# Retention, routed expert layer, cross-attention and ternary feed-forward over 2048 tokens

A Trainium2 kernel in raw Bass, and a series of changes to it. Each change is traced through the code, then its result is given.

The kernel runs in phases over 2048 tokens held in `x_all`, working on pairs of 128-token tiles (`NP` is 8 pairs) and, in the expert phase, on pairs of experts. Each engine has its own instruction stream, and `run_steps` unrolls a software pipeline on it: in step t a stage with lag L is called for item t - L, in the order of the list. Counting semaphores, awaited through `hold`, order the engines; most two-slot buffers are indexed by `c % 2`. In the last phase gpsimd gathers expert rows and computes reciprocal deviations, the vector engine combines, normalises and scales, the scalar engine copies, exponentiates and quantises, and the tensor engine multiplies. PSUM bank 4 is shared there by `x2t`, `pt` and `xqt`, and banks 0 and 1 by `project(0, t)` and `down`.

## The inputs

The reference program's inputs, by name, type and shape:

~~~text
x: float32 [32, 64, 256]
ctx_2048: float32 [32, 64, 256]
mask_BxS2_bk0: bool [32, 64]
g_xattn: float32 [2]
g_ffn: float32 [2]
L0_xattn_Wh: float32 [2, 128, 128]
L0_xattn_wg_w: float32 [256, 256]
L0_xattn_wo_w: float32 [256, 256]
L0_xattn_gn_gamma: float32 [256]
L0_xattn_gn_beta: float32 [256]
L0_ffn_gate_w: float32 [32, 256]
L0_ffn_bias_corr: float32 [32]
L0_ffn_up_w: float32 [32, 128, 256]
L0_ffn_down_w: float32 [32, 256, 128]
L0_ffn_shared_up_w: float32 [512, 256]
L0_ffn_shared_down_w: float32 [256, 512]
L1_ffn_w_gate: float32 [1024, 256]
L1_ffn_w_up: float32 [1024, 256]
L1_ffn_w_down: float32 [256, 1024]
L1_ffn_ln_weight: float32 [1024]
~~~

## The kernel

This version passes the check below. Parts that the changes do not touch are left out, as marked.

~~~python
from contextlib import ExitStack
import concourse.bass as bass
import numpy as np
from concourse import mybir
F32 = mybir.dt.float32
F16 = mybir.dt.float16
BF16 = mybir.dt.bfloat16
U32 = mybir.dt.uint32
I32 = mybir.dt.int32
U8 = mybir.dt.uint8
ALU = mybir.AluOpType
ACT = mybir.ActivationFunctionType
AX = mybir.AxisListType
P = 128
B, S, D = 32, 64, 256
T = B * S
NT = T // P
NP = NT // 2
K = D // P
H, HD = 2, 128
E, G, TOPG, TOPK, CAP = 32, 8, 4, 4, 128
HS = 512
NHS = HS // P
I = 1024
NI = I // P
NG = E // 2
ROUTE_SCALE = 2.5
GN_EPS, LN_EPS, RMS_EPS, Q_EPS = 1e-3, 1e-5, 1e-6, 1e-5
ROUND = 1.5 * 2.0 ** 23
ROUND_LOW = float(np.float16(1536.0).view(np.int16))
ROUND_16 = ROUND + ROUND_LOW
NEG = -1.6e31
SM_SCALE = 1.0 / 16.0
RA, RA_MASK = 25, 22
RA_STARTS = (0, 1, 2, 6, 7, 9, 11, 12, 13, 14, 15, 17, 19, 20, 21, 23, 24)
RB = 17
RB_STARTS = (0, 2, 4, 6)
class Item:
    def __init__(self, c, j=None):
        self.c, self.j, self.slot = c, j, c % 2
    def at(self, per=1, plus=0):
        if self.j is None:
            return self.c * per + plus
        assert self.c * per + plus >= 0
        return self.j * (2 * per) + (self.c * per + plus)
    def below(self, n):
        return self.j is None and self.c < n
def run_steps(eng, n, stages):
    top = max(lag for lag, _ in stages)
    first = top + 2
    turns = 0
    def step(t):
        for lag, stage in stages:
            if 0 <= t - lag < n:
                stage(Item(t - lag), (t - lag) % 2)
    for t in range(first):
        step(t)
    if turns:
        with eng.Fori(0, turns) as j:
            for k in range(2):
                for lag, stage in stages:
                    stage(Item(first + k - lag, j), (first + k - lag) % 2)
    for t in range(first + 2 * turns, n + top):
        step(t)
def slot_free(done, i, per=1):
    return [] if i.below(2) else [(done, i.at(per, -per))]
def free(done, i, per=1, plus=0):
    return [] if i.below(1) else [(done, i.at(per, plus))]
def landed(i, s):
    return i.at(8, 16 - 8 * s)
def landed_before(done, i, s):
    return [] if i.below(2) else [(done, i.at(8, -8 * s))]
def build(nc, a, out):
    with ExitStack() as ctx:
        def sb(name, shape, dt=F32):
            return ctx.enter_context(nc.sbuf_tensor(name, shape, dt))
        def sem(name):
            return ctx.enter_context(nc.semaphore(name))
        psum = ctx.enter_context(nc.psum_tensor("psum", [P, 8, 512], F32))
        xn_dram = nc.dram_tensor("xn_dram", (T, D), F32, kind="Internal").ap()
        ye_dram = nc.dram_tensor("ye_dram", (E * CAP, D), F32, kind="Internal").ap()
# ... lines 82 to 165 left out
        dst = sb("dst", [P, 2, TOPK])
        ck = sb("ck", [P, 8, P], F16)
        te = gram[:, 0, :].bitcast(F16).rearrange("p (t n) -> p t n", t=2)
        idxf = sb("idxf", [P, E])
        tix = sb("tix", [P, 2, 2], I32)
# ... lines 171 to 174 left out
        hr = zr
        h2T = tr
        yr = rh[:, :, 0:2 * D].rearrange("p s (t d) -> p s t d", t=2)
        smx = sb("smx", [P, 2, 2])
# ... lines 179 to 182 left out
        prt = sb("prt", [P, 2, 2])
        pT = rh[:, 1, 0:4 * P].rearrange("p (s m) -> p s m", s=2)
        x3n = zr
        ident16 = sb("ident16", [P, P], F16)
        q_up, q_down = sb("q_up", [P, 1]), sb("q_down", [P, 1])
        amx = sb("amx", [P, 2, 2])
        qc = sb("qc", [P, 2, 2])
        qs = sb("qs", [P, 2, 2])
        cgu = sb("cgu", [P, 2, 2, 2])
        xq = tr
        xq16 = tr[:, :, :, :].bitcast(F16).rearrange("p s t (d w) -> p s t d w", w=2)
        xqT = rh[:, 0, 4 * P:8 * P].bitcast(BF16).rearrange("p (s k t) -> p s k t", s=2, k=K)
        upf = upT[:, :, :, :].rearrange("p e k h -> p (e k h)")
        sg = upf[:, 0:2048].rearrange("p (t i) -> p t i", t=2)
        hh = upf[:, 2048:6144].rearrange("p (s t i) -> p s t i", s=2, t=2)
        sqj = upf[:, 6144:7168]
        lnw = upf[:, 7168:8192]
        dnf = dnT[:, :, :].rearrange("p e d -> p (e d)")
        hw = dnf[:, 2048:6144].rearrange("p (s t i) -> p s t i", s=2, t=2)
        hq = dnf[:, 6144:8192].rearrange("p (t i) -> p t i", t=2)
        hq16 = dnf[:, 6144:8192].bitcast(F16).rearrange("p (t i w) -> p t i w", t=2, w=2)
        hqT = dnf[:, 0:1024].bitcast(BF16).rearrange("p (t i) -> p t i", t=2)
        mnegb = shup[0:2, :, :].rearrange("p k n -> p (k n)").bitcast(BF16).rearrange("p (n a m) -> p n a m", n=NT, a=2)
        sst = sb("sst", [P, 2, 2])
        msq = sb("msq", [P, 2, 2])
        rq = sb("rq", [P, 2, 2])
        ham = sb("ham", [P, 2, 2])
        hs1 = sb("hs1", [P, 2, 5, 2])
        c_in = sem("consts_in")
        c_x = [sem(f"x_in{i}") for i in range(2)]
# ... lines 213 to 245 left out
        c4 = [sem(f"combined{t}") for t in range(2)]
        rs4, xn4 = sem("x2_rstd"), sem("x2_normed")
        t4, xT4, sc4, mx4, ex4 = sem("x2_transposed"), sem("x2T_copied"), sem("scores4"), sem("scores_max"), sem("exp_done")
        pt4, pc4, ro4, x34 = sem("p_transposed"), sem("pT_copied"), sem("read_out"), sem("x3_stats")
# ... lines 250 to 261 left out
        def hold(eng, *waits):
            waits = [(s, v) for s, v in waits if not isinstance(v, int) or v > 0]
            if eng.engine in wait_values and any(not isinstance(v, int) for _, v in waits):
                regs = iter(wait_values[eng.engine])
                values = []
                for _, v in waits:
                    if not isinstance(v, int):
                        reg = next(regs)
                        eng.reg_mov(reg, v)
                        v = reg
                    values.append(v)
                eng.wait_ge(half_ok, 1)
                waits = [(s, v) for (s, _), v in zip(waits, values)]
            for s, v in waits:
                eng.wait_ge(s, v)
        def tiles(i, n=2):
            return bass.ds(i.at(2), n)
        def tok(i):
            return bass.ds(i.at(2 * P), 2 * P)
        def xt(i, t):
            return x_all[:, bass.ds(i.at(2, t), 1), :].rearrange("p a d -> p (a d)")
        def bank(b, *shape):
            v = psum[:, b, :]
            if len(shape) == 2:
                return v.rearrange("p (a b) -> p a b", a=shape[0])
            return v
        block = ctx.enter_context(nc.Block())
        @block.sync
        def _(sp):
            for name, t in (("whT", whT), ("wh", wh)):
                sp.dma_start(t[:, :, :], a[name]).then_inc(c_in, 16)
            sp.dma_start(ident[:, :], a["c_ident"]).then_inc(c_in, 16)
            sp.dma_start(dn[:, :, :], a["c_dn"]).then_inc(c_in, 16)
            xv = a["x"].rearrange("(n p) d -> p n d", p=P)
            cv = a["ctx"].rearrange("(n p) d -> p n d", p=P)
            ctv = a["ctxT"].rearrange("(k p) t -> p k t", p=P)
            for i in range(2):
                sp.dma_start(x_all[:, tiles(Item(i)), :], xv[:, tiles(Item(i)), :]).then_inc(c_x[i], 16)
            with sp.Fori(0, (NP - 2) // 2) as j:
                for k in range(2):
                    i = Item(2 + k, j)
                    hold(sp, (c_x[k], i.at(8, -8 * k)))
                    sp.dma_start(x_all[:, tiles(i), :], xv[:, tiles(i), :]).then_inc(c_x[k], 16)
            sp.wait_ge(v1, NP // 2)
            for name, t in (("wg", wg), ("wo", wo), ("gateT", gateT), ("shup", shup), ("shdn", shdn), ("gnp", gnp)):
                sp.dma_start(t[:, :, :], a[name]).then_inc(c_w2, 16)
            for name, t in (("c_tri", tri), ("c_iota_c", iota_c), ("c_iota_e", iota_e), ("c_tokid", tokid)):
                sp.dma_start(t[:, :], a[name]).then_inc(c_w2, 16)
            sp.dma_start(biasc[:, :], a["bias"].to_broadcast([P, E])).then_inc(c_w2, 16)
            sp.wait_ge(v1, NP)
            sp.dma_start(upT[:, :, :, :], a["upT"]).then_inc(c_w3, 16)
            sp.dma_start(dnT[:, :, :], a["dnT"]).then_inc(c_w3, 16)
            sp.dma_start(ctx_all[:, :, :], cv).then_inc(c_ctx, 16)
            sp.dma_start(ctxT_all[:, :, :], ctv).then_inc(c_ctx, 16)
            xnv = xn_dram.rearrange("(n p) d -> p n d", p=P)
            def store_xn(i, s):
                hold(sp, (xn2, i.at(2, 2)))
                sp.dma_start(xnv[:, tiles(i), :], xn[:, s, :, :]).then_inc(xnst[s], 16)
            run_steps(sp, NP - 1, [(0, store_xn)])
            sp.wait_ge(o2, NP)
            sp.wait_ge(w2, NP)
            for n, name in enumerate(("w_gate", "w_up", "w_down")):
                sp.dma_start(wraw[:, n, :], a[name]).then_inc(c_w4, 16)
            store_xn(Item(NP - 1), (NP - 1) % 2)
            yev = ye_dram.rearrange("(e c) d -> c e d", c=CAP)
            def store_ye(i, s):
                hold(sp, (yc3, i.at(1, 1)))
                sp.dma_start(yev[:, tiles(i), :], yr[:, s, :, :]).then_inc(yst[s], 16)
            run_steps(sp, NG, [(0, store_ye)])
            sp.wait_ge(yc3, NG)
            sp.dma_start(lnw, a["lnw"].to_broadcast([P, I])).then_inc(c_lnw, 16)
            ov = out.rearrange("(n p) d -> p n d", p=P)
            def store_out(i, s):
                hold(sp, (fo[0], i.c + 1), (fo[1], i.c + 1))
                sp.dma_start(ov[:, tiles(i), :], x_all[:, tiles(i), :]).then_inc(ost[s], 16)
            run_steps(sp, NP, [(0, store_out)])
            for s in range(2):
                sp.wait_ge(ost[s], 16 * NP // 2)
        @block.gpsimd
        def _(pl):
            pl.memset(mhalf[:, :], -0.5).then_inc(half_ok, 1)
            pl.dma_start(gates[:, :], a["gates"].to_broadcast([P, 4])).then_inc(gates_in, 16)
            pl.dma_start(msk[:, :, :], a["mask"]).then_inc(mask_in, 16)
            pl.memset(ones[:, :], 1.0)
            pl.memset(onesf[:, :], 1.0)
            pl.memset(mround[:, :], -ROUND)
            pl.memset(mone[:, :], -1.0)
            pl.memset(q_up[:, :], ROUND_16)
            pl.memset(q_down[:, :], -1536.0)
            pl.memset(mcum[:, :], 0.0)
            pl.memset(idxf[:, :], 0.0)
            pl.memset(bda[:, :, :], 0.0)
            pl.memset(sel[:, :], 1.0).then_inc(half_ok, 1)
            pl.wait_ge(half_ok, 2)
            pl.affine_select(out=sel[:, :], in_=sel[:, :], compare_op=ALU.is_ge, fill=0.0, base=0,
                             pattern=[[1, P]], channel_multiplier=-S).then_inc(half_ok, 1)
            pl.wait_ge(half_ok, 3)
            pl.affine_select(out=sel[:, :], in_=sel[:, :], compare_op=ALU.is_ge, fill=0.0, base=S - 1,
                             pattern=[[-1, P]], channel_multiplier=S).then_inc(half_ok, 1)
            def rstd_shift(stats, val, mvb, veb, rsb, sh, eps, done):
                def stage(i, s):
                    hold(pl, (stats, val(i)))
                    pl.tensor_scalar(veb[:, s, :], mvb[:, s, :, 1], eps, None, ALU.add).then_inc(done, 1)
                    pl.tensor_scalar(sh[:, s, :], mvb[:, s, :, 0], -1.0, None, ALU.mult).then_inc(done, 1)
                    hold(pl, (done, i.at(4, 1)))
                    pl.tensor_tensor(rsb[:, s, :], veb[:, s, :], mhalf[:, 0:2], ALU.pow).then_inc(done, 1)
                    hold(pl, (done, i.at(4, 3)))
                    pl.tensor_tensor(sh[:, s, :], sh[:, s, :], rsb[:, s, :], ALU.mult).then_inc(done, 1)
                return stage
            def rstd(stats, val, mvb, veb, rsb, eps, done):
                def stage(i, s):
                    hold(pl, (stats, val(i)))
                    pl.tensor_scalar(veb[:, s, :], mvb[:, s, :, 1], eps, None, ALU.add).then_inc(done, 1)
                    hold(pl, (done, i.at(2, 1)))
                    pl.tensor_tensor(rsb[:, s, :], veb[:, s, :], mhalf[:, 0:2], ALU.pow).then_inc(done, 1)
                return stage
            run_steps(pl, NP, [(0, rstd(st1, lambda i: i.at(4, 4), mv, ve, rs, LN_EPS, rs1))])
            def route_weights(i, s):
                hold(pl, (ra, i.at(RA, RA)), *free(rb, i, RB))
                pl.tensor_scalar(wden[:, :, :], wden[:, :, :], 1e-20, None, ALU.add).then_inc(wns, 1)
                hold(pl, (wns, i.at(4, 1)))
                pl.tensor_tensor(wrec[:, :, 0], wden[:, :, 0], mone[:, :], ALU.pow).then_inc(wns, 1)
# ... lines 384 to 389 left out
            run_steps(pl, NP, [
                (3, route_weights), (0, rstd_shift(sto, lambda i: i.at(4, 4), mv, ve, rs, sh, GN_EPS, rso)),
                (1, rstd_shift(x2, lambda i: i.at(5, 5), mvx, vex, rsx, shx, LN_EPS, rs2))])
            pl.wait_ge(su2, NP)
            pl.wait_ge(mask_in, 16)
            for b in range(2):
                ins = pl.tensor_scalar(mnegb[:, :, b, :], msk8[:, :, :], -1.0, -NEG, ALU.add, ALU.mult)
            ins.then_inc(mk, 1)
            pl.wait_ge(mk, 1)
# ... lines 399 to 403 left out
                def stage(i, s):
                    hold(pl, (tixs[e], i.at(1, 1)), *slot_free(t3[e], i))
                    pl.indirect_dma_start(out=xe[:, s, e, :], out_offset=None, in_=xn_dram[:, :],
                                          in_offset=bass.IndirectOffsetOnAxis(ap=tix[:, s, e:e + 1], axis=0),
                                          bounds_check=T - 1, oob_is_err=False).then_inc(xg[2 * s + e], 16)
# ... lines 409 to 411 left out
            for s in range(2):
                pl.wait_ge(yst[s], 16 * NG // 2)
            def rows(t, part):
                def stage(i, s):
                    hold(pl, (c4[t], 6 * (i.c - 2) + 4))
                    for k in range(2 * part, 2 * part + 2):
                        pl.indirect_dma_start(
                            out=gath[:, s, t * TOPK + k, :], out_offset=None, in_=ye_dram[:, :],
                            in_offset=bass.IndirectOffsetOnAxis(ap=dst_all[:, 2 * i.c + t, k:k + 1], axis=0),
                            bounds_check=E * CAP - 1, oob_is_err=False).then_inc(gin[s][t], 16)
                return stage
            def x2_rstd(i, s):
                hold(pl, (c4[0], 6 * (i.c + 1)), (c4[1], 6 * (i.c + 1)))
                rstd_shift(c4[1], lambda i: 6 * (i.c + 1), mv, ve, rs, sh, LN_EPS, rs4)(i, s)
            def h_rstd(i, s):
                n = i.c
                hold(pl, (ssd[0], n + 1), (ssd[1], n + 1), (hsd, 5 * (n - 1)))
                pl.tensor_scalar(msq[:, s, :], sst[:, s, :], 1.0 / I, RMS_EPS, ALU.mult, ALU.add).then_inc(hss, 1)
                hold(pl, (hss, 2 * n + 1))
                pl.tensor_tensor(rq[:, s, :], msq[:, s, :], mhalf[:, 0:2], ALU.pow).then_inc(hss, 1)
            pl.wait_ge(rb, RB * NP)
            run_steps(pl, NP, [
                (5, h_rstd), (3, rstd(x34, lambda i: i.at(8, 8), mvx, vex, rsx, LN_EPS, rs5)), (1, rows(1, 0)),
                (1, rows(1, 1)), (0, rows(0, 0)), (0, rows(0, 1)), (1, x2_rstd)])
        @block.scalar
        def _(act):
            def copy_to(dst_ap, src, done, func=ACT.Copy, **kw):
                return act.activation(dst_ap, src, func, **kw).then_inc(done, 1)
            ring = a["ctxT"].rearrange("(k p) t -> p k t", p=P)
            def load_ring(i, s):
                hold(act, *slot_free(s1, i))
                act.dma_start(cring[:, s, :, :], ring[:, :, tok(i)]).then_inc(c_cr[s], 16)
            load_ring(Item(0), 0)
# ... lines 445 to 449 left out
            def p1_v(i, s):
                hold(act, (v1, i.at(1, 1)))
                copy_to(v_all[:, tiles(i), :], bank(1, 2, D), vc1)
            def p1_t(i, s):
                hold(act, (t1, i.at(1, 1)))
                copy_to(xhT_all[:, :, tok(i)], bank(2, K, 2 * P), xhT1)
            def load_ring_next(i, s):
                if not i.below(2):
                    load_ring(i, s)
            load_ring(Item(1), 1)
            run_steps(act, NP, [(2, p1_v), (0, load_ring_next), (0, p1_t)])
            def normalise(rsem, src, s, rsb, sh, done, dest, i, *waits):
                hold(act, (rsem, i.at(4, 4)), *waits)
                for t in range(2):
                    act.activation(dest[:, s, t, :], src(t), ACT.Identity, scale=rsb[:, s, t:t + 1],
                                   bias=sh[:, s, t:t + 1]).then_inc(done, 1)
            def z(i, s):
                normalise(rso, lambda t: bank(0, 2, D)[:, t, :], s, rs, sh, z2, zr, i, *slot_free(zt2, i))
            def xn_(i, s):
                normalise(rs2, lambda t: xt(i, t), s, rsx, shx, xn2, xn, i, *slot_free(t2, i),
                          *landed_before(xnst[s], i, s))
            def affine(i, s):
                hold(act, (zt2, i.at(1, 1)), *slot_free(wy2, i))
                for k in range(K):
                    ins = act.activation(tr[:, s, k, :], bank(2, K, 2 * P)[:, k, :], ACT.Identity,
                                         scale=gnp[:, 0, k:k + 1], bias=gnp[:, 1, k:k + 1])
                ins.then_inc(aff, 1)
            def copy_xnT(i, s):
                hold(act, (t2, i.at(1, 1)), *slot_free(su2, i))
                copy_to(xnT[:, s, :, :], bank(2, K, 2 * P), xnT2)
            def tanh_logits(i, s):
                hold(act, (lg2, i.at(1, 1)), *free(ra, i, RA))
                copy_to(lgt[:, :], bank(5)[:, 0:2 * E], lt2, ACT.Tanh, scale=0.5)
            def relu_shared(i, s):
                hold(act, (su2, i.at(1, 1)), *slot_free(sd2, i))
                copy_to(rh[:, s, :].rearrange("p (b n) -> p b n", b=2), psum[:, 6:8, :], rl2, ACT.Relu)
            def square_shared(i, s):
                hold(act, (rl2, i.at(1, 1)))
                copy_to(rh[:, s, :], rh[:, s, :], sq2, ACT.Square)
# ... lines 489 to 492 left out
                def stage(i, s):
                    hold(act, *slot_free(t3[e], i))
                    act.activation(tix[:, s, e:e + 1], idxf[:, bass.ds(i.at(2, e), 1)], ACT.Copy).then_inc(tixs[e], 1)
                return stage
            def copy_xeT(i, s):
                hold(act, (t3[0], i.at(1, 1)), (t3[1], i.at(1, 1)), *slot_free(u3, i))
                copy_to(xeT[:, s, :, :], bank(2, K, 2 * P), xeT3)
# ... lines 500 to 506 left out
            run_steps(act, NG, [(0, token_index(0)), (4, square_h), (2, copy_xeT), (0, token_index(1))])
            def x2n(i, s):
                normalise(rs4, lambda t: xt(i, t), s, rs, sh, xn4, xn, i, (t4, i.c - 1))
            def copy_x2T(i, s):
                hold(act, (t4, i.c + 1), (sc4, i.c - 1))
                copy_to(xnT[:, s, :, :], bank(4, K, 2 * P), xT4)
            def exps(i, s):
                hold(act, (mx4, 2 * (i.c + 1)), (pt4, i.c - 1))
                for t in range(2):
                    ins = act.activation(pexp[:, s, t, :], bank(5)[:, t * P:(t + 1) * P], ACT.Exp, scale=SM_SCALE,
                                         bias=nmx[:, s, t:t + 1], accum_out=psumr[:, s, t:t + 1])
                ins.then_inc(ex4, 1)
            def copy_pT(i, s):
                hold(act, (pt4, i.c + 1), (ro4, i.c - 1))
                copy_to(pT[:, s, :], bank(4)[:, 0:2 * P], pc4, ACT.Identity, scale=tg[:, 1:2])
            def copy_xqT(i, s):
                hold(act, (t5, i.c + 1), (gu[1], i.c - 1), (ga[1], i.c - 1))
                copy_to(xqT[:, s, :, :], bank(4, K, 2 * P), qT5, ACT.Identity, bias=q_down[:, :])
            def silu(t):
                def stage(i, s):
                    hold(act, (ga[t], i.c + 1), (hd[t], i.c))
                    act.activation(sg[:, t, :].rearrange("p (b n) -> p b n", b=2), psum[:, 0:2, :], ACT.Silu,
                                   scale=cgu[:, s, 0, t:t + 1]).then_inc(sl[t], 1)
                return stage
            def sumsq(t):
                def stage(i, s):
                    hold(act, (hd[t], i.c + 1), (ssd[1 - t], i.c + (0 if t == 0 else 1)), (hss, 2 * (i.c - 1)))
                    act.activation(sqj, hh[:, s, t, :], ACT.Square, accum_out=sst[:, s, t:t + 1]).then_inc(ssd[t], 1)
                return stage
            def hquant(t):
                def stage(i, s):
                    hold(act, (hsd, 5 * (i.c + 1)), (hwd[t], 2 * (i.c + 1)), (ht, 4 * i.c - 2 + 2 * t))
                    copy_to(hq[:, t, :], hw[:, s, t, :], hqd[t], ACT.Identity, scale=hs1[:, s, 3, t:t + 1],
                            bias=q_up[:, :])
                return stage
            def copy_hqT(c):
                t, b = divmod(c, 2)
                def stage(i, s):
                    hold(act, (ht, 4 * i.c + c + 1), (dwn[t], i.c))
                    copy_to(hqT[:, t, b * 512:(b + 1) * 512], bank(7), hc, ACT.Identity, bias=q_down[:, :])
                return stage
            def load_table(func, n):
                def stage(i, s):
                    hold(act, (tbl, 2 * i.c + n))
                    act.activation(table[:, :], mround[:, :], func).then_inc(tbl, 1)
                return stage
            run_steps(act, NP, [
                (5, copy_hqT(2)), (3, silu(1)), (1, copy_x2T), (5, copy_hqT(3)), (4, hquant(0)), (4, hquant(1)),
                (1, load_table(ACT.Exp, 0)), (1, exps), (2, copy_xqT), (4, copy_hqT(0)), (3, sumsq(0)), (1, copy_pT),
                (4, copy_hqT(1)), (1, load_table(ACT.Silu, 1)), (2, silu(0)), (3, sumsq(1)), (0, x2n)])
        @block.tensor
        def _(pe):
            def mm_(o, l, r, first=True, last=True):
                return pe.matmul(o, l, r, start=first, stop=last, skip_group_check=True)
            pe.wait_ge(half_ok, 4)
            pe.wait_ge(c_in, 16 * 4)
            for h in range(H):
                ins = mm_(bank(0)[:, h * HD:(h + 1) * HD], whT[:, h, :], whT[:, h, :])
            ins.then_inc(gram_ps, 1)
# ... lines 566 to 678 left out
            def p3_t(e):
                def stage(i, s):
                    hold(pe, (xg[2 * s + e], landed(i, s)), *free(xeT3, i))
                    for k in range(K):
                        ins = pe.transpose(bank(2, K, 2 * P)[:, k, e * P:(e + 1) * P],
                                           xe[:, s, e, k * P:(k + 1) * P], ident[:, :])
                    ins.then_inc(t3[e], 1)
                return stage
# ... lines 687 to 702 left out
                    w = dnT[:, bass.ds(i.at(2, e), 1), :]
                    ins = mm_(bank(s, 2, D)[:, e, :], h2T[:, s, 0, e * P:(e + 1) * P],
                              w.rearrange("p a d -> p (a d)"))
                ins.then_inc(yd3, 1)
            pe.wait_ge(wq_a, 3)
            mm_(bank(6)[:, 0:3], onesf[:, :], wabs[:, 0:3]).then_inc(wq_s, 1)
            pe.wait_ge(c_w3, 32)
            run_steps(pe, NG, [(0, p3_t(0)), (2, p3_ht), (0, p3_t(1)), (1, p3_u), (2, p3_d)])
            def x2t(i, s):
                hold(pe, (xn4, 2 * (i.c + 1)), (pc4, i.c))
                for t in range(2):
                    for k in range(K):
                        ins = pe.transpose(bank(4, K, 2 * P)[:, k, t * P:(t + 1) * P],
                                           xn[:, s, t, k * P:(k + 1) * P], ident[:, :])
                ins.then_inc(t4, 1)
            def score(i, s):
                hold(pe, (xT4, i.c + 1), (ex4, i.c))
                for t in range(2):
                    o = bank(5)[:, t * P:(t + 1) * P]
                    mm_(o, sel[:, :], mnegb[:, bass.ds(2 * i.c + t, 1), :, :].rearrange("p n a m -> p (n a m)"),
                        True, False)
                    for k in range(K):
                        ins = mm_(o, xnT[:, s, k, t * P:(t + 1) * P],
                                  ctxT_all[:, k, bass.ds(2 * i.c * P + t * P, P)], False, k == K - 1)
                ins.then_inc(sc4, 1)
            def pt(i, s):
                hold(pe, (ex4, i.c + 1), (xT4, i.c + 1), (qT5, i.c))
                for t in range(2):
                    ins = pe.transpose(bank(4)[:, t * P:(t + 1) * P], pexp[:, s, t, :], ident[:, :])
                ins.then_inc(pt4, 1)
            def read(i, s):
                hold(pe, (pc4, i.c + 1), (x34, 8 * i.c - 4))
                for t in range(2):
                    ins = mm_(bank(6, 2, D)[:, t, :], pT[:, s, t * P:(t + 1) * P],
                              ctx_all[:, bass.ds(2 * i.c + t, 1), :].rearrange("p a d -> p (a d)"))
                ins.then_inc(ro4, 1)
            def xqt(i, s):
                hold(pe, (q5, 2 * (i.c + 1)), (xT4, min(i.c + 2, NP)), (pc4, i.c + 1))
                for t in range(2):
                    for k in range(K):
                        ins = mm_(bank(4, K, 2 * P)[:, k, t * P:(t + 1) * P],
                                  xq16[:, s, t, k * P:(k + 1) * P, 0], ident16[:, :])
                ins.then_inc(t5, 1)
            def project(w, t, *before):
                def stage(i, s):
                    hold(pe, (qT5, i.c + 1), *[(b[0], min(i.c + b[1], NP)) for b in before])
                    for b in range(2):
                        for k in range(K):
                            ins = mm_(psum[:, 2 * w + b, :], xqT[:, s, k, t * P:(t + 1) * P],
                                      q_w[:, w, k * I + b * 512:k * I + (b + 1) * 512], k == 0, k == K - 1)
                    ins.then_inc((gu if w else ga)[t], 1)
                return stage
            def hqt(c):
                t, b = divmod(c, 2)
                def stage(i, s):
                    hold(pe, (hqd[t], i.c + 1), (hc, 4 * i.c + c))
                    for n in range(4):
                        ins = mm_(bank(7)[:, n * P:(n + 1) * P],
                                  hq16[:, t, (4 * b + n) * P:(4 * b + n + 1) * P, 0], ident16[:, :])
                    ins.then_inc(ht, 1)
                return stage
            def down(t, *before):
                def stage(i, s):
                    hold(pe, (hc, 4 * i.c + 2 * t + 2), (fo[t], i.c), *[(b[0], min(i.c + b[1], NP)) for b in before])
                    for c in range(NI):
                        ins = mm_(bank(t)[:, 0:D], hqT[:, t, c * P:(c + 1) * P],
                                  q_w[:, 2, c * D:(c + 1) * D], c == 0, c == NI - 1)
                    ins.then_inc(dwn[t], 1)
                return stage
            pe.wait_ge(c_ctx, 32)
            pe.wait_ge(mk, 2)
            pe.wait_ge(wqs, 3 * NG)
            pe.wait_ge(id16, 1)
            run_steps(pe, NP, [
                (4, hqt(1)), (2, project(0, 0, (sl[1], 0), (fo[0], -2), (fo[1], -2))), (1, read), (4, hqt(2)),
                (2, project(1, 0, (hd[1], 0))), (2, project(0, 1, (sl[0], 1))), (0, x2t), (4, hqt(3)),
                (4, down(0, (sl[1], 3))), (0, score), (4, down(1, (sl[1], 3))), (3, hqt(0)), (1, xqt),
                (2, project(1, 1, (hd[0], 1))), (0, pt)])
        @block.vector
        def _(dve):
            class Chain:
                def __init__(self, s_, i, per, n=0):
                    self.s, self.i, self.per, self.n = s_, i, per, n
                def __call__(self, ins):
                    self.n += 1
                    return ins.then_inc(self.s, 1)
                def sync(self, but=0):
                    hold(dve, (self.s, self.i.at(self.per, self.n - but)))
                def end(self):
                    assert self.n == self.per, (self.n, self.per)
            def stats(c, src, s, bnb, mvb):
                for t in range(2):
                    c(dve.bn_stats(bnb[:, s, t, :], src(t)))
                for t in range(2):
                    c.sync(1 - t)
                    c(dve.bn_aggr(mvb[:, s, t, :], bnb[:, s, t, :]))
            dve.wait_ge(half_ok, 1)
            def p1_stats(i, s):
                n16 = landed(i, s)
                hold(dve, (c_x[s], n16))
                c = Chain(st1, i, 4)
                stats(c, lambda t: xt(i, t), s, bn, mv)
                c.end()
            def normalise(rsem, src, s, i, mvb, rsb, done, dest, *waits):
                hold(dve, (rsem, i.at(2, 2)), *waits)
                for t in range(2):
                    dve.tensor_scalar(dest[:, s, t, :], src(t), mvb[:, s, t, 0:1], rsb[:, s, t:t + 1],
                                      ALU.subtract, ALU.mult).then_inc(done, 1)
            def xtile(i):
                return lambda t: xt(i, t)
            def p1_norm(i, s):
                normalise(rs1, xtile(i), s, i, mv, rs, xh1, xn, (st1, i.at(4, 4)), *slot_free(t1, i))
            def p1_pt(i, s):
                hold(dve, (pt1, i.at(1, 1)), *slot_free(s1, i))
                dve.tensor_copy(ptr[:, s, :, :], bank(0, H, 2 * P)).then_inc(ptc1, 1)
# ... lines 818 to 851 left out
            def shared(i, s):
                hold(dve, (sd2, i.at(1, 1)))
                dve.scalar_tensor_tensor(x_all[:, tiles(i), :], bank(4, 2, D), tg[:, 2:3], x_all[:, tiles(i), :],
                                         ALU.mult, ALU.add).then_inc(sa2, 1)
            def route_a(part):
                def stage(i, s):
# ... lines 858 to 943 left out
            def add_slots(i, s):
                hold(dve, (ix2, i.at(1, 1)), *free(ia2, i))
                dve.tensor_tensor(idxf[:, :], bank(1)[:, 2 * E:3 * E], idxf[:, :], ALU.add).then_inc(ia2, 1)
            dve.wait_ge(c_w2, 16 * 11)
            dve.wait_ge(tg_ok, 1)
# ... lines 949 to 957 left out
            def copy_y(i, s):
                st = landed_before(yst[s], i, s)
                hold(dve, (yd3, i.at(1, 1)), *st)
                dve.tensor_copy(yr[:, s, :, :], bank(s, 2, D)).then_inc(yc3, 1)
            dve.tensor_copy(ident16[:, :], ident[:, :]).then_inc(id16, 1)
            dve.wait_ge(wq_s, 1)
            dve.tensor_scalar(wmean[:, :], bank(6)[:, 0:3], 1.0 / (I * D), Q_EPS, ALU.mult, ALU.max).then_inc(wq_r, 1)
# ... lines 965 to 968 left out
            def ternary(i, s):
# ... lines 970 to 974 left out
                c.sync()
                c(dve.tensor_scalar(v, v, ROUND, ROUND + 1.0, ALU.add, ALU.min))
                c.sync()
                c(dve.tensor_scalar(q_w[:, :, cols], v, ROUND - 1.0, ROUND, ALU.max, ALU.subtract))
                c.end()
            run_steps(dve, NG, [(1, ternary), (3, copy_y), (1, relu_h)])
            def combine(t):
                def stage(i, s):
                    c = Chain(c4[t], i, 6)
                    hold(dve, (gin[s][t], 16 * TOPK * (i.c // 2 + 1)))
                    for k in range(TOPK):
                        if k > 0:
                            c.sync()
                        w = wk_all[:, bass.ds(2 * i.c + t, 1), k:k + 1].rearrange("p a b -> p (a b)")
                        c(dve.scalar_tensor_tensor(xt(i, t), gath[:, s, t * TOPK + k, :], w, xt(i, t),
                                                   ALU.mult, ALU.add))
                    c.sync()
                    c(dve.bn_stats(bn[:, s, t, :], xt(i, t)))
                    c.sync()
                    c(dve.bn_aggr(mv[:, s, t, :], bn[:, s, t, :]))
                    c.end()
                return stage
            def smax(i, s):
                hold(dve, (sc4, i.at(1, 1)), *slot_free(x34, i, 8))
                dve.tensor_reduce(smx[:, s, :], bank(5)[:, 0:2 * P].rearrange("p (t m) -> p t m", t=2), AX.X, ALU.max)\
                   .then_inc(mx4, 1)
                hold(dve, (mx4, i.at(2, 1)))
                dve.tensor_scalar(nmx[:, s, :], smx[:, s, :], -SM_SCALE, None, ALU.mult).then_inc(mx4, 1)
            def x3(i, s):
                hold(dve, (ex4, i.at(1, 1)))
                c = Chain(x34, i, 8)
                c(dve.reciprocal(prec[:, s, :], psumr[:, s, :]))
                c.sync()
                c(dve.scalar_tensor_tensor(prt[:, s, :], smx[:, s, :], NEG / 2, prec[:, s, :], ALU.is_gt, ALU.mult))
                c.sync()
                hold(dve, (ro4, i.at(1, 1)))
                for t in range(2):
                    c(dve.scalar_tensor_tensor(xt(i, t), bank(6, 2, D)[:, t, :], prt[:, s, t:t + 1], xt(i, t),
                                               ALU.mult, ALU.add))
                c.sync()
                stats(c, xtile(i), s, bnx, mvx)
                c.end()
            def x3_norm(i, s):
                hold(dve, (rs5, 2 * (i.c + 1)), (x34, 8 * (i.c + 1)))
                for t in range(2):
                    dve.tensor_scalar(x3n[:, s, t, :], xt(i, t), mvx[:, s, t, 0:1], rsx[:, s, t:t + 1],
                                      ALU.subtract, ALU.mult).then_inc(xn5, 1)
            def x3_absmax(i, s):
                hold(dve, (xn5, 2 * (i.c + 1)))
                dve.tensor_reduce(amx[:, s, :], x3n[:, s, :, :], AX.X, ALU.max, apply_absolute_value=True)\
                   .then_inc(qa5, 1)
            def x_scale(i, s):
                hold(dve, (qa5, i.c + 1))
                c = Chain(xsc, i, 3)
                c(dve.tensor_scalar(qc[:, s, :], amx[:, s, :], Q_EPS, 1.0 / 127.0, ALU.max, ALU.mult))
                c.sync()
                c(dve.reciprocal(qs[:, s, :], qc[:, s, :]))
                c(dve.tensor_tensor(cgu[:, s, :, :], qc[:, s, None, :].to_broadcast([P, 2, 2]),
                                    wmean[:, 0:2, None].to_broadcast([P, 2, 2]), ALU.mult))
                c.end()
            def x3_quant(i, s):
                hold(dve, (xsc, i.at(3, 3)), *slot_free(t5, i))
                for t in range(2):
                    dve.tensor_scalar(xq[:, s, t, :], x3n[:, s, t, :], qs[:, s, t:t + 1], ROUND_16, ALU.mult, ALU.add)\
                       .then_inc(q5, 1)
            def h_(t):
                def stage(i, s):
                    hold(dve, (gu[t], i.c + 1), (sl[t], i.c + 1), (ssd[t], i.c - 1))
                    dve.scalar_tensor_tensor(hh[:, s, t, :].rearrange("p (b n) -> p b n", b=2), psum[:, 2:4, :],
                                             cgu[:, s, 1, t:t + 1], sg[:, t, :].rearrange("p (b n) -> p b n", b=2),
                                             ALU.mult, ALU.mult).then_inc(hd[t], 1)
                return stage
            def hw_(t):
                def stage(i, s):
                    hold(dve, (hd[t], i.c + 1), (hqd[t], i.c - 1))
                    dve.tensor_tensor(hw[:, s, t, :], hh[:, s, t, :], lnw[:, :], ALU.mult).then_inc(hwd[t], 1)
                    hold(dve, (hwd[t], 2 * i.c + 1))
                    dve.tensor_reduce(ham[:, s, t:t + 1], hw[:, s, t, :], AX.X, ALU.max, apply_absolute_value=True)\
                       .then_inc(hwd[t], 1)
                return stage
            def hscale(i, s):
                hold(dve, (hss, 2 * (i.c + 1)), (hwd[0], 2 * (i.c + 1)), (hwd[1], 2 * (i.c + 1)),
                     (hqd[0], i.c - 1), (hqd[1], i.c - 1))
# ... lines 1058 to 1066 left out
                c.end()
            def final(t):
                def stage(i, s):
                    hold(dve, (dwn[t], i.c + 1), (hsd, 5 * (i.c + 1)))
                    dve.scalar_tensor_tensor(xt(i, t), bank(t)[:, 0:D], hs1[:, s, 4, t:t + 1], xt(i, t),
                                             ALU.mult, ALU.add).then_inc(fo[t], 1)
                return stage
            dve.wait_ge(c_lnw, 16)
            run_steps(dve, NP, [
                (4, hw_(1)), (2, x3), (3, h_(0)), (4, hscale), (0, combine(0)), (2, x3_norm), (2, x3_absmax),
                (2, x_scale), (1, smax), (2, x3_quant), (3, hw_(0)), (5, final(0)), (5, final(1)), (3, h_(1)),
                (0, combine(1))])
def decay_masks():
    gam = (1.0 - 2.0 ** (-5.0 - np.arange(H, dtype=np.float32))).astype(np.float32)
    idx = np.arange(S, dtype=np.float32)
    expo = idx[None, :] - idx[:, None]
    d = np.where(expo[None] <= 0, gam[:, None, None] ** np.minimum(expo, 0)[None], np.float32(0)).astype(np.float32)
    d = d / np.sqrt(d.sum(axis=-1))[:, None, :]
    return np.ascontiguousarray((d / np.sqrt(np.float32(HD))).astype(np.float32).transpose(1, 0, 2))
def kernel(**inputs):
    import concourse.bacc as _bacc
    import ml_dtypes
    from concourse.bass_utils import run_bass_kernel_spmd as _run
    v = {k: np.asarray(w) for k, w in inputs.items()}
    def cont(w):
        return np.ascontiguousarray(w)
    def blocks(w, rows=P):
        return cont(w.reshape(-1, rows, w.shape[-1]).transpose(1, 0, 2))
    feeds = {
        "x": cont(v["x"].reshape(T, D)),
        "ctx": cont(v["ctx_2048"].reshape(T, D)),
        "ctxT": cont(v["ctx_2048"].reshape(T, D).T),
        "mask": cont(v["mask_BxS2_bk0"].reshape(NT, 2, S).transpose(1, 0, 2)).view(np.int32),
        "gates": cont(np.concatenate([v["g_xattn"], v["g_ffn"]])[None]),
        "wh": cont(v["L0_xattn_Wh"].transpose(1, 0, 2)),
        "whT": cont(v["L0_xattn_Wh"].transpose(2, 0, 1)),
        "wg": blocks(v["L0_xattn_wg_w"]),
        "wo": blocks(v["L0_xattn_wo_w"]),
        "gnp": cont(np.stack([v["L0_xattn_gn_gamma"].reshape(K, P), v["L0_xattn_gn_beta"].reshape(K, P)])
                    .transpose(2, 0, 1)),
        "gateT": blocks(cont(v["L0_ffn_gate_w"].T)),
# ... lines 1108 to 1115 left out
        "lnw": cont(v["L1_ffn_ln_weight"][None]),
        "c_ident": np.eye(P, dtype=np.float32),
        "c_dn": decay_masks(),
        "c_tri": np.triu(np.ones((P, P), np.float32), 1).astype(ml_dtypes.bfloat16),
        "c_iota_c": np.tile(np.arange(P, dtype=np.float16), (P, 1)),
        "c_iota_e": np.tile(np.arange(E, dtype=np.float32), (P, 1)),
        "c_tokid": (np.arange(NT)[None, :] * P + np.arange(P)[:, None]).astype(np.float32),
    }
    nc = _bacc.Bacc("TRN2", target_bir_lowering=False, num_devices=1)
    arrays, aps = {}, {}
    for name, w in feeds.items():
        arrays[f"in_{name}_dram"] = w
        aps[name] = nc.dram_tensor(f"in_{name}_dram", w.shape, mybir.dt.from_np(w.dtype), kind="ExternalInput").ap()
    out = nc.dram_tensor("out_0_dram", (T, D), F32, kind="ExternalOutput").ap()
# ... lines 1130 to 1133 left out
~~~

## The check

Each version is built for the chip and then run in the instruction-level simulator with its race detector on. The run must end, and the outputs must be finite and agree with the reference within bounds. A version can fail by a data race (a PSUM bank conflict among them), a semaphore race, a deadlock, NaN or inf, wrong values, a read of memory that it has not written, or a refusal by the build. The simulator fills memory that was never written with NaN and refuses most reads of bytes that still belong to an earlier tile.

## Change 1, to the kernel above

~~~diff
--- before.py
+++ after.py
@@ -774,10 +774,10 @@
             pe.wait_ge(wqs, 3 * NG)
             pe.wait_ge(id16, 1)
             run_steps(pe, NP, [
-                (4, hqt(1)), (2, project(0, 0, (sl[1], 0), (fo[0], -2), (fo[1], -2))), (1, read), (4, hqt(2)),
-                (2, project(1, 0, (hd[1], 0))), (2, project(0, 1, (sl[0], 1))), (0, x2t), (4, hqt(3)),
-                (4, down(0, (sl[1], 3))), (0, score), (4, down(1, (sl[1], 3))), (3, hqt(0)), (1, xqt),
-                (2, project(1, 1, (hd[0], 1))), (0, pt)])
+                (4, hqt(0)), (3, project(1, 1, (hd[0], 1))), (2, project(0, 0, (sl[1], 0))), (4, hqt(1)), (0, x2t),
+                (2, project(1, 0, (hd[1], 0))), (5, down(1, (sl[0], 4))), (4, hqt(2)), (0, score),
+                (4, down(0, (sl[0], 3))), (4, hqt(3)), (0, pt),
+                (2, project(0, 1, (sl[0], 1), (fo[0], -1), (fo[1], -2))), (0, read), (1, xqt)])
         @block.vector
         def _(dve):
             class Chain:
~~~

The change reorders the tensor engine's stages in the last phase, shifts some lags, and alters the waits passed to `project` and `down`. Two things are to be checked: whether every `qT5` count that `pt` waits for rests on an `xqt` queued ahead of it, and whether the `sl` and `fo` waits protect banks 0 and 1 until `silu` and `final` have read them.

`pt` keeps the wait `(qT5, i.c)`, so item 1 needs `qT5` at 1. `copy_xqT` of item 0 makes that increment after `t5` reaches 1, and `xqt` of item 0 raises `t5`. The new list has `(0, pt)` before `(1, xqt)`, so step 1 queues `pt` of item 1 ahead of `xqt` of item 0. Matmuls start in program order, by the Trainium skill's TensorE page. `pt` waits for `copy_xqT`, `copy_xqT` for `xqt`, and `xqt` for its place behind `pt`; `t5` and `qT5` stay at 0.

On banks 0 and 1, step t queues `project(0, 0)`, `down(1)` of item t - 5, `down(0)` of item t - 4, then `project(0, 1)`. Both `down` stages ask `sl[0]` for t - 1, and `project(0, 1)` asks `fo[0]` for t - 3 and `fo[1]` for t - 4. `project(0, 0)` asks `sl[1]` for t - 2, which covers the `project(0, 1)` before it. Through step 9 those counts cover the reads; in step 10, with no `project(0, 0)` left, `down(1)` of item 5 relies on `hc` at 24, which `copy_hqT(3)` raises behind `silu(1)` of item 7.

`xqt` of item 0 asks `pc4` only for 1, although `pt` of item 1 writes bank 4 before it; but `read` of item 1, queued between them, asks `pc4` for 2.

Verdict: it deadlocks.

Result: the version deadlocked.

~~~text
DeadlockException: Deadlock detected!
simulate(): machine quiescent with 22 timeline(s) still parked — deadlock:
  core 0 I-1397: parked on SemWait { wait: SyncWait { sync_type: semaphore, id: 201, ant_name: Some("xq_transposed"), wait_mode: sem_ge_imm, wait_value: Some(1), wait_reg: None }, receive_overhead_ns: 8 }
  core 0 I-1399: parked on DeviceAcquire { device: Engine { engine: Activation, component: WAIT_STAGE }, role: OTHER, parts: DeviceParts { mask: 65535, mode: 0 } }
  core 0 I-1401: parked on DeviceAcquire { device: Engine { engine: Activation, component: WAIT_STAGE }, role: OTHER, parts: DeviceParts { mask: 65535, mode: 0 } }
  core 0 I-1403: parked on DeviceAcquire { device: Engine { engine: Activation, component: WAIT_STAGE }, role: OTHER, parts: DeviceParts { mask: 65535, mode: 0 } }
[cut]
~~~

## Change 2, to the kernel above

~~~diff
--- before.py
+++ after.py
@@ -431,8 +431,9 @@
                 pl.tensor_tensor(rq[:, s, :], msq[:, s, :], mhalf[:, 0:2], ALU.pow).then_inc(hss, 1)
             pl.wait_ge(rb, RB * NP)
             run_steps(pl, NP, [
-                (5, h_rstd), (3, rstd(x34, lambda i: i.at(8, 8), mvx, vex, rsx, LN_EPS, rs5)), (1, rows(1, 0)),
-                (1, rows(1, 1)), (0, rows(0, 0)), (0, rows(0, 1)), (1, x2_rstd)])
+                (1, rows(0, 1)), (2, x2_rstd), (1, rows(1, 0)),
+                (3, rstd_shift(x34, lambda i: i.at(8, 8), mvx, vex, rsx, shx, LN_EPS, rs5)), (5, h_rstd),
+                (1, rows(1, 1)), (0, rows(0, 0))])
         @block.scalar
         def _(act):
             def copy_to(dst_ap, src, done, func=ACT.Copy, **kw):
@@ -519,6 +520,8 @@
             def copy_pT(i, s):
                 hold(act, (pt4, i.c + 1), (ro4, i.c - 1))
                 copy_to(pT[:, s, :], bank(4)[:, 0:2 * P], pc4, ACT.Identity, scale=tg[:, 1:2])
+            def x3_norm(i, s):
+                normalise(rs5, lambda t: xt(i, t), s, rsx, shx, xn5, x3n, i, (q5, 2 * (i.c - 1)))
             def copy_xqT(i, s):
                 hold(act, (t5, i.c + 1), (gu[1], i.c - 1), (ga[1], i.c - 1))
                 copy_to(xqT[:, s, :, :], bank(4, K, 2 * P), qT5, ACT.Identity, bias=q_down[:, :])
@@ -551,9 +554,10 @@
                     act.activation(table[:, :], mround[:, :], func).then_inc(tbl, 1)
                 return stage
             run_steps(act, NP, [
-                (5, copy_hqT(2)), (3, silu(1)), (1, copy_x2T), (5, copy_hqT(3)), (4, hquant(0)), (4, hquant(1)),
-                (1, load_table(ACT.Exp, 0)), (1, exps), (2, copy_xqT), (4, copy_hqT(0)), (3, sumsq(0)), (1, copy_pT),
-                (4, copy_hqT(1)), (1, load_table(ACT.Silu, 1)), (2, silu(0)), (3, sumsq(1)), (0, x2n)])
+                (2, copy_xqT), (4, copy_hqT(0)), (4, hquant(1)), (0, x2n), (2, silu(0)), (4, copy_hqT(1)),
+                (0, copy_x2T), (3, sumsq(1)), (0, load_table(ACT.Exp, 0)), (1, x3_norm), (4, copy_hqT(2)),
+                (2, sumsq(0)), (0, exps), (4, copy_hqT(3)), (0, copy_pT), (0, load_table(ACT.Silu, 1)),
+                (3, hquant(0)), (2, silu(1))])
         @block.tensor
         def _(pe):
             def mm_(o, l, r, first=True, last=True):
@@ -709,7 +713,7 @@
             pe.wait_ge(c_w3, 32)
             run_steps(pe, NG, [(0, p3_t(0)), (2, p3_ht), (0, p3_t(1)), (1, p3_u), (2, p3_d)])
             def x2t(i, s):
-                hold(pe, (xn4, 2 * (i.c + 1)), (pc4, i.c))
+                hold(pe, (xn4, 2 * (i.c + 1)), (pc4, i.c), (qT5, i.c - 1))
                 for t in range(2):
                     for k in range(K):
                         ins = pe.transpose(bank(4, K, 2 * P)[:, k, t * P:(t + 1) * P],
@@ -726,7 +730,7 @@
                                   ctxT_all[:, k, bass.ds(2 * i.c * P + t * P, P)], False, k == K - 1)
                 ins.then_inc(sc4, 1)
             def pt(i, s):
-                hold(pe, (ex4, i.c + 1), (xT4, i.c + 1), (qT5, i.c))
+                hold(pe, (ex4, i.c + 1), (xT4, i.c + 1))
                 for t in range(2):
                     ins = pe.transpose(bank(4)[:, t * P:(t + 1) * P], pexp[:, s, t, :], ident[:, :])
                 ins.then_inc(pt4, 1)
@@ -737,7 +741,7 @@
                               ctx_all[:, bass.ds(2 * i.c + t, 1), :].rearrange("p a d -> p (a d)"))
                 ins.then_inc(ro4, 1)
             def xqt(i, s):
-                hold(pe, (q5, 2 * (i.c + 1)), (xT4, min(i.c + 2, NP)), (pc4, i.c + 1))
+                hold(pe, (q5, 2 * (i.c + 1)), (pc4, min(i.c + 2, NP)))
                 for t in range(2):
                     for k in range(K):
                         ins = mm_(bank(4, K, 2 * P)[:, k, t * P:(t + 1) * P],
@@ -774,10 +778,10 @@
             pe.wait_ge(wqs, 3 * NG)
             pe.wait_ge(id16, 1)
             run_steps(pe, NP, [
-                (4, hqt(1)), (2, project(0, 0, (sl[1], 0), (fo[0], -2), (fo[1], -2))), (1, read), (4, hqt(2)),
-                (2, project(1, 0, (hd[1], 0))), (2, project(0, 1, (sl[0], 1))), (0, x2t), (4, hqt(3)),
-                (4, down(0, (sl[1], 3))), (0, score), (4, down(1, (sl[1], 3))), (3, hqt(0)), (1, xqt),
-                (2, project(1, 1, (hd[0], 1))), (0, pt)])
+                (4, hqt(0)), (3, project(1, 1, (hd[0], 1))), (2, project(0, 0, (sl[1], 0))), (4, hqt(1)), (0, x2t),
+                (2, project(1, 0, (hd[1], 0))), (5, down(1, (sl[0], 4))), (4, hqt(2)), (0, score),
+                (4, down(0, (sl[0], 3))), (4, hqt(3)), (0, pt),
+                (2, project(0, 1, (sl[0], 1), (fo[0], -1), (fo[1], -2))), (0, read), (1, xqt)])
         @block.vector
         def _(dve):
             class Chain:
@@ -1014,11 +1018,6 @@
                 c.sync()
                 stats(c, xtile(i), s, bnx, mvx)
                 c.end()
-            def x3_norm(i, s):
-                hold(dve, (rs5, 2 * (i.c + 1)), (x34, 8 * (i.c + 1)))
-                for t in range(2):
-                    dve.tensor_scalar(x3n[:, s, t, :], xt(i, t), mvx[:, s, t, 0:1], rsx[:, s, t:t + 1],
-                                      ALU.subtract, ALU.mult).then_inc(xn5, 1)
             def x3_absmax(i, s):
                 hold(dve, (xn5, 2 * (i.c + 1)))
                 dve.tensor_reduce(amx[:, s, :], x3n[:, s, :, :], AX.X, ALU.max, apply_absolute_value=True)\
@@ -1073,9 +1072,8 @@
                 return stage
             dve.wait_ge(c_lnw, 16)
             run_steps(dve, NP, [
-                (4, hw_(1)), (2, x3), (3, h_(0)), (4, hscale), (0, combine(0)), (2, x3_norm), (2, x3_absmax),
-                (2, x_scale), (1, smax), (2, x3_quant), (3, hw_(0)), (5, final(0)), (5, final(1)), (3, h_(1)),
-                (0, combine(1))])
+                (2, x3), (4, h_(1)), (4, hw_(1)), (0, combine(0)), (3, h_(0)), (6, final(1)), (1, smax), (4, hscale),
+                (5, final(0)), (2, x3_absmax), (2, x_scale), (2, x3_quant), (0, combine(1)), (3, hw_(0))])
 def decay_masks():
     gam = (1.0 - 2.0 ** (-5.0 - np.arange(H, dtype=np.float32))).astype(np.float32)
     idx = np.arange(S, dtype=np.float32)
~~~

The change moves `x3_norm` to the scalar engine, reorders the last phase on four engines, and rewrites the waits around bank 4. Two things are to be checked: whether `x2t`, `pt` and `xqt` each write bank 4 only after its previous contents have been copied out, and whether every count awaited in the new orders can be reached without a cycle of waits.

Step t queues on bank 4 `x2t` of item t, `pt` of item t, then `xqt` of item t - 1. `pt` waits for `(xT4, i.c + 1)`, the copy of that `x2t`. `xqt` waits for `pc4` at t + 1, the copy of that `pt`. `x2t` waits for `qT5` at t - 1, the copy of the preceding `xqt`; in step 1 `(pc4, i.c)` serves instead. In step 8 `xqt` of item 7 follows `xqt` of item 6, but `project(0, 0)` of item 6, queued between them, waits for `qT5` at 7. Every content is copied out first. `x3n` carries the wait `(q5, 2 * (i.c - 1))`, and banks 0 and 1 the waits traced in Change 1; in step 10 `hqt(1)` of item 6, queued ahead of `down(1)` of item 5, waits for `hc` at 25, which `copy_hqT(0)` raises behind `silu(1)` of item 7.

`pt` of item t rests on `exps`, `smax` and `score` of item t, and `score` is queued ahead. `x3_norm` of item t - 1, ahead of `exps`, rests on `x3`, whose `read` was queued in step t - 1. `xqt` then needs `copy_pT` of item t and `x3_quant` of item t - 1, and neither awaits it. `project(0, 1)` asks `fo[0]` for t - 3, from `down(0)` of item t - 4, queued ahead. No circle closes.

Verdict: it passes the check.

Result: the version passed the check.

## Change 3, to the kernel above

~~~diff
--- before.py
+++ after.py
@@ -26,9 +26,8 @@
 NG = E // 2
 ROUTE_SCALE = 2.5
 GN_EPS, LN_EPS, RMS_EPS, Q_EPS = 1e-3, 1e-5, 1e-6, 1e-5
+ROUND16 = 1536.0
 ROUND = 1.5 * 2.0 ** 23
-ROUND_LOW = float(np.float16(1536.0).view(np.int16))
-ROUND_16 = ROUND + ROUND_LOW
 NEG = -1.6e31
 SM_SCALE = 1.0 / 16.0
 RA, RA_MASK = 25, 22
@@ -189,8 +188,7 @@
         qc = sb("qc", [P, 2, 2])
         qs = sb("qs", [P, 2, 2])
         cgu = sb("cgu", [P, 2, 2, 2])
-        xq = tr
-        xq16 = tr[:, :, :, :].bitcast(F16).rearrange("p s t (d w) -> p s t d w", w=2)
+        xq = tr[:, 0, :, :].bitcast(F16).rearrange("p k (s t d) -> p (k s) t d", s=1, t=2)
         xqT = rh[:, 0, 4 * P:8 * P].bitcast(BF16).rearrange("p (s k t) -> p s k t", s=2, k=K)
         upf = upT[:, :, :, :].rearrange("p e k h -> p (e k h)")
         sg = upf[:, 0:2048].rearrange("p (t i) -> p t i", t=2)
@@ -199,8 +197,7 @@
         lnw = upf[:, 7168:8192]
         dnf = dnT[:, :, :].rearrange("p e d -> p (e d)")
         hw = dnf[:, 2048:6144].rearrange("p (s t i) -> p s t i", s=2, t=2)
-        hq = dnf[:, 6144:8192].rearrange("p (t i) -> p t i", t=2)
-        hq16 = dnf[:, 6144:8192].bitcast(F16).rearrange("p (t i w) -> p t i w", t=2, w=2)
+        hq = dnf[:, 6144:7168].bitcast(F16).rearrange("p (t i) -> p t i", t=2)
         hqT = dnf[:, 0:1024].bitcast(BF16).rearrange("p (t i) -> p t i", t=2)
         mnegb = shup[0:2, :, :].rearrange("p k n -> p (k n)").bitcast(BF16).rearrange("p (n a m) -> p n a m", n=NT, a=2)
         sst = sb("sst", [P, 2, 2])
@@ -346,8 +343,8 @@
             pl.memset(onesf[:, :], 1.0)
             pl.memset(mround[:, :], -ROUND)
             pl.memset(mone[:, :], -1.0)
-            pl.memset(q_up[:, :], ROUND_16)
-            pl.memset(q_down[:, :], -1536.0)
+            pl.memset(q_up[:, :], ROUND16)
+            pl.memset(q_down[:, :], -ROUND16)
             pl.memset(mcum[:, :], 0.0)
             pl.memset(idxf[:, :], 0.0)
             pl.memset(bda[:, :, :], 0.0)
@@ -726,7 +723,7 @@
                                   ctxT_all[:, k, bass.ds(2 * i.c * P + t * P, P)], False, k == K - 1)
                 ins.then_inc(sc4, 1)
             def pt(i, s):
-                hold(pe, (ex4, i.c + 1), (xT4, i.c + 1), (qT5, i.c))
+                hold(pe, (ex4, i.c + 1), (xT4, i.c + 1))
                 for t in range(2):
                     ins = pe.transpose(bank(4)[:, t * P:(t + 1) * P], pexp[:, s, t, :], ident[:, :])
                 ins.then_inc(pt4, 1)
@@ -737,11 +734,11 @@
                               ctx_all[:, bass.ds(2 * i.c + t, 1), :].rearrange("p a d -> p (a d)"))
                 ins.then_inc(ro4, 1)
             def xqt(i, s):
-                hold(pe, (q5, 2 * (i.c + 1)), (xT4, min(i.c + 2, NP)), (pc4, i.c + 1))
+                hold(pe, (q5, 2 * (i.c + 1)), (pc4, min(i.c + 2, NP)))
                 for t in range(2):
                     for k in range(K):
                         ins = mm_(bank(4, K, 2 * P)[:, k, t * P:(t + 1) * P],
-                                  xq16[:, s, t, k * P:(k + 1) * P, 0], ident16[:, :])
+                                  xq[:, s, t, k * P:(k + 1) * P], ident16[:, :])
                 ins.then_inc(t5, 1)
             def project(w, t, *before):
                 def stage(i, s):
@@ -758,7 +755,7 @@
                     hold(pe, (hqd[t], i.c + 1), (hc, 4 * i.c + c))
                     for n in range(4):
                         ins = mm_(bank(7)[:, n * P:(n + 1) * P],
-                                  hq16[:, t, (4 * b + n) * P:(4 * b + n + 1) * P, 0], ident16[:, :])
+                                  hq[:, t, (4 * b + n) * P:(4 * b + n + 1) * P], ident16[:, :])
                     ins.then_inc(ht, 1)
                 return stage
             def down(t, *before):
@@ -1035,7 +1032,7 @@
             def x3_quant(i, s):
                 hold(dve, (xsc, i.at(3, 3)), *slot_free(t5, i))
                 for t in range(2):
-                    dve.tensor_scalar(xq[:, s, t, :], x3n[:, s, t, :], qs[:, s, t:t + 1], ROUND_16, ALU.mult, ALU.add)\
+                    dve.tensor_scalar(xq[:, s, t, :], x3n[:, s, t, :], qs[:, s, t:t + 1], ROUND16, ALU.mult, ALU.add)\
                        .then_inc(q5, 1)
             def h_(t):
                 def stage(i, s):
~~~

The change rounds activations by adding 1536 with float16 output, packs `xq` and `hq` as dense float16, and alters the waits of `pt` and `xqt`. Two things are to be checked: whether the `pc4` count that `xqt` awaits depends only on `pt` stages queued ahead of it, and whether the float16 values in `xq` and `hq` are the intended integers plus 1536.

`xqt` now waits for `(pc4, min(i.c + 2, NP))`, so item 0 needs `pc4` at 2. `copy_pT` of item 1 makes the second increment, after `pt4` reaches 2 from `pt` of item 1. The tensor list has `(1, xqt)` before `(0, pt)`: step 1 queues `xqt` of item 0 ahead of `pt` of item 1, and matmuls start in program order by the Trainium skill's TensorE page. The scalar list closes a second circle: in step 2 `copy_xqT` of item 0 stands ahead of `copy_pT` of item 1 and waits for `t5` at 1, which the blocked `xqt` raises. `pc4` stays at 1 and `t5` at 0.

`qs` is the reciprocal of `amx`, raised to at least `Q_EPS`, over 127, so the sum with 1536 lies between 1409 and 1663. Float16 values from 1024 to 2048 are spaced by 1, so `xq` holds integers plus 1536; `hquant` adds the same 1536 through `q_up`.

`pt` also lost `(qT5, i.c)`, which guarded bank 4 until `copy_xqT` had read it; stuck behind `xqt`, it never gets that far.

Verdict: it deadlocks.

Result: the version deadlocked.

~~~text
DeadlockException: Deadlock detected!
simulate(): machine quiescent with 26 timeline(s) still parked — deadlock:
  core 0 I-1397: parked on SemWait { wait: SyncWait { sync_type: semaphore, id: 201, ant_name: Some("xq_transposed"), wait_mode: sem_ge_imm, wait_value: Some(1), wait_reg: None }, receive_overhead_ns: 8 }
  core 0 I-1399: parked on DeviceAcquire { device: Engine { engine: Activation, component: WAIT_STAGE }, role: OTHER, parts: DeviceParts { mask: 65535, mode: 0 } }
  core 0 I-1401: parked on DeviceAcquire { device: Engine { engine: Activation, component: WAIT_STAGE }, role: OTHER, parts: DeviceParts { mask: 65535, mode: 0 } }
  core 0 I-1403: parked on DeviceAcquire { device: Engine { engine: Activation, component: WAIT_STAGE }, role: OTHER, parts: DeviceParts { mask: 65535, mode: 0 } }
[cut]
~~~
